# A change to a kernel

A Trainium2 kernel in raw Bass. Each change is traced through the code before it is run; then its result is given, and at the end why.

## The inputs

From the reference program:

~~~python
kernel_name = 'mk_adaln_ffn_d1_seqx_r4_020e3a'
~~~

The reference program's inputs, by name, type and shape:

~~~text
x: float32 [64, 64, 512]
cond_2048: float32 [64, 512]
L0_cond_W_ih: float32 [512, 1536]
L0_cond_W_hh: float32 [512, 1536]
L0_cond_b_ih: float32 [1536]
L0_cond_b_hh: float32 [1536]
L0_ffn_w_gate: float32 [1408, 512]
L0_ffn_w_up: float32 [1408, 512]
L0_ffn_w_down: float32 [512, 1408]
L0_ffn_up_reorder_index: int32 [512]
L0_ffn_down_reorder_index: int32 [1408]
~~~

## The kernel

This version passes the check below. Parts that the changes do not touch are left out, as marked.

~~~python
import struct
from contextlib import ExitStack
import concourse.bass as bass
from concourse import mybir
ALU = mybir.AluOpType
ACT = mybir.ActivationFunctionType
AX = mybir.AxisListType.X
F32 = mybir.dt.float32
BF16 = mybir.dt.bfloat16
F16 = mybir.dt.float16
I16 = mybir.dt.int16
I32 = mybir.dt.int32
P = 128
# ... lines 14 to 23 left out
X_SUMS = 4
# ... lines 25 to 28 left out
ROUND = 1.5 * 2.0 ** 23
COARSE = 2.0 ** 5
GRID_UP = ROUND * COARSE
GRID_ONE = ROUND
GRID_DOWN = ROUND / COARSE
EXP32_MASK = 0x7F800000
HIGH12_MASK = -4096
BK = 16
BUFS = 4
PAIR = 2
SK = 8
W3, WX, W1, W2, W0, W00 = range(6)
W_KINDS = 6
A0, A1, A2, A1H, A3, A2H = range(6)
A_KINDS = 6
LOW_ROWS = (A0, A1, A0, A0, A2, A2, A1H, A3)
LOW_LOADS = ((0, W3, 5), (5, W1, 3))
WHOLE_ROWS = (A0, A1)
WHOLE_LOAD = (W0, 2)
SUM_ROWS = (A1H, A2H, A0, A0, A1H, A0, A1H, A0)
SUM_LOADS = ((0, W2, 2), (2, W3, 6))
HIGH_ONE = 2.0 ** 15
# ... lines 51 to 68 left out
def build(nc, x, cond, w_ih, w_hh, b_ih, b_hh, w_gate, w_up, w_down, up_idx, dn_idx, out):
    B, T, D = x.shape
    I = w_gate.shape[0]
    G3 = 3 * D
    KD = D // P
    KI = I // P
# ... lines 75 to 82 left out
    with ctx:
# ... lines 84 to 98 left out
        ident = sb("ident", [P, P])
# ... lines 100 to 102 left out
        GU, DN, CUT = KD * 2 * I, KI * D, 6 * KD * B
        quantised = sb("quantised", [P, GU + DN + CUT], F16)
# ... lines 105 to 107 left out
        LOW_A, WHOLE_A = 3 * NB * 2 * B // 2, 2 * NB * B // 2
        first_shared = sb("first_shared", [P, LOW_A + WHOLE_A])
        wh = first_shared[:, 0:KD * G3].rearrange("p (k n) -> p k n", k=KD)
        RAW = LOW_A // 3
        SLOTS = 6
# ... lines 113 to 118 left out
        rows = second_shared[:, 0:2 * I + D]
# ... lines 120 to 133 left out
        NBK = D // BK
        SUBS = BK // SK
        UC = G3 // 2 // 2
        OPERANDS = 4
        PB = P // BK
        Q = 32
        WHOLE_KINDS = len(WHOLE_ROWS)
        LOW_SEL = B - SK
        WHOLE_SEL = (WHOLE_KINDS - 1) * SK
        with ExitStack() as ex:
            def esb(name, shape, dt=F32):
                return ex.enter_context(nc.sbuf_tensor(name, shape, dt))
            w_rows = nc.dram_tensor("w_rows", [2 * NBK, SUBS * W_KINDS * SK, G3], F16, kind="Internal").ap()
            scale = esb("scale", [P, OPERANDS])
# ... lines 148 to 164 left out
            ROWS_H, ROWS_X2, ROWS_X0 = range(3)
            H0 = X_SUMS
            pieces = nc.dram_tensor("pieces", [X_SUMS + 1, A_KINDS, SK, NBK * SUBS, B], F16, kind="Internal").ap()
            low_a = first_shared[:, 0:LOW_A].bitcast(F16).rearrange("p (a c s b) -> p a c s b", a=3, c=NBK, s=SUBS)
            whole_a = first_shared[:, LOW_A:].bitcast(F16).rearrange("p (m c b) -> p m c b", m=2, c=NBK)
            LOW_ROWS_IN = 16 * 2 * len(LOW_ROWS)
            FINE_ROWS_IN = LOW_ROWS_IN + 16 * 2 * SUBS * WHOLE_KINDS
            def esem(name):
                return ex.enter_context(nc.semaphore(name))
            x_rows_in = [esem("x_rows_in0"), esem("x_rows_in1")]
            x_turned = esem("x_turned")
            x_copied = esem("x_copied")
            x_placed = esem("x_placed")
            x_summed = esem("x_summed")
            x_out_ok = esem("x_out_ok")
# ... lines 180 to 185 stand in the diff
            def cut(v, link, src, unit, rest, rest_h, piece):
                vt, vs = nc.vector.tensor_tensor, nc.vector.tensor_scalar
                yield link(vs(rest, src, unit, None, ALU.mult))
                yield link(vs(piece[A0], rest, GRID_ONE, GRID_ONE, ALU.add, ALU.subtract))
                yield link(vt(rest, rest, piece[A0], ALU.subtract))
                yield link(nc.vector.tensor_copy(piece[A1H], rest))
                yield link(vt(rest_h, rest, piece[A1H], ALU.subtract))
                yield link(nc.vector.tensor_copy(piece[A2H], rest_h))
                yield link(vs(piece[A1], rest, GRID_DOWN, GRID_DOWN, ALU.add, ALU.subtract))
                yield link(vt(rest, rest, piece[A1], ALU.subtract))
                yield link(nc.vector.tensor_copy(piece[A2], rest))
                yield link(vt(rest, rest, piece[A2], ALU.subtract))
                yield link(nc.vector.tensor_copy(piece[A3], rest))
            CUTS = 11
            PIECES_OUT = 16 * A_KINDS
            def put_pieces(eng, operand, split_a):
                for kind in range(A_KINDS):
                    eng.dma_start(pieces[operand, kind].rearrange("k (g n) b -> n k g b", g=KD),
                                  split_a[:, kind].rearrange("p (g b) -> p g b", b=B)).then_inc(pieces_out, 16)
            def load_low(eng, operand, kinds, slot):
                for r, kind in enumerate(kinds):
                    for u in range(2):
                        at = u * B + r * SK
                        eng.dma_start(low_a[at:at + SK, slot].rearrange("k c s b -> k (c s) b"),
                                      pieces[operand, kind]).then_inc(rows_of_in[slot], 16)
            def load_whole(eng, operand, m, slot):
                for u in range(2):
                    for sub in range(SUBS):
                        for j, kind in enumerate(WHOLE_ROWS):
                            at = u * B + Q + (sub * WHOLE_KINDS + j) * SK
                            eng.dma_start(whole_a[at:at + SK, m],
                                          pieces[operand, kind].rearrange("k (c s) b -> s k c b", s=SUBS)[sub]).then_inc(rows_of_in[slot], 16)
# ... lines 218 to 220 left out
            def load_rows(a, j):
                for s in range(2):
                    t = EXACT + 2 * j + s
                    a.dma_start(x_rows[s * B:(s + 1) * B, j % 2, :], x[:, t:t + 1, :].rearrange("b t d -> b (t d)")).then_inc(x_rows_in[j % 2], 16)
# ... lines 225 to 270 left out
            with ExitStack() as sx:
                def ssb(name, shape, dt=F32):
# ... lines 273 to 281 stand in the diff
                peaks = ssb("peaks", [P, OPERANDS])
                peak = ssb("peak", [OPERANDS, 1])
# ... lines 284 to 291 left out
                first_split = ssb("first_split", [P, 2, A_KINDS, KD * B], F16)
                first_rest = ssb("first_rest", [P, 2, KD * B])
                id_z = ssem("id_z")
                id_ok = ssem("id_ok")
                raw_in = [ssem(f"raw_in{n}") for n in range(CHUNKS)]
# ... lines 297 to 299 left out
                pks = ssem("pks")
                pk = ssem("pk")
# ... lines 302 to 313 stand in the diff
                plain_sum = ssem("plain_sum")
                plain_ok = ssem("plain_ok")
                first_turned = ssem("first_turned")
                first_cut = ssem("first_cut")
                ps_k = psum[:, 0, :]
# ... lines 319 to 333 stand in the diff
                            sp.dma_start(raw[:, n, :], w_src[n // KD][n % KD * P:(n % KD + 1) * P, :]).then_inc(raw_in[n], 16)
                            if n == 1:
                                sp.dma_start(x_flat[0:B, 0:EXACT * D], x[:, 0:EXACT, :].rearrange("b t d -> b (t d)")).then_inc(x_max_in, 16)
                                sp.dma_start(x_flat[B:2 * B, 0:D], cond[:, :]).then_inc(x_max_in, 16)
                        for m, b_dram in enumerate((b_ih, b_hh)):
                            for half in range(2):
# ... lines 340 to 405 stand in the diff
                        def link(ins):
                            n[0] += 1
                            ins.then_inc(pk, 1)
                            v.wait_ge(pk, n[0])
                        made = [0]
                        def const(ins):
                            made[0] += 1
                            ins.then_inc(consts, 1)
# ... lines 414 to 418 left out
                        v.wait_ge(id_ok, 1)
                        eights = ident[:].rearrange("p (n k) -> p n k", k=SK)
                        for sub in range(SUBS):
                            nc.vector.tensor_copy(low_sel[:, :, LOW_SEL + sub * B:LOW_SEL + sub * B + SK], eights[:, sub::SUBS, :])
                            for part in range(2):
                                at = WHOLE_SEL + part * B + Q + sub * WHOLE_KINDS * SK
                                nc.vector.tensor_copy(whole_sel[:, :, at:at + SK], eights[:, sub::SUBS, :])
                        for sub in range(SUBS):
                            k = slice(sub * SK, (sub + 1) * SK)
                            at = sub * B // SK
# ... lines 429 to 431 left out
                            at = (Q + sub * WHOLE_KINDS * SK) // SK
# ... lines 433 to 456 left out
                        v.wait_ge(max_done, CHUNKS)
# ... lines 458 to 466 left out
                        nc.vector.tensor_scalar(spread[:], ident[0:OPERANDS, 0:OPERANDS], power[:], None, ALU.mult).then_inc(spread_ok, 1)
# ... lines 468 to 475 left out
                        def cut_link(ins):
                            cuts[0] += 1
                            ins.then_inc(first_cut, 1)
                            v.wait_ge(first_cut, cuts[0])
                        v.wait_ge(first_turned, 1)
                        for j, src in enumerate((turned_x[0], turned_h0)):
                            for _ in cut(v, cut_link, src, scale[:, 2 + j:3 + j], first_rest[:, 0], first_rest[:, 1],
# ... lines 483 to 503 stand in the diff
                            if c < PLAIN:
                                v.wait_ge(plain_sum, c + 1)
                                for at, (tile, part) in enumerate(zip(ps_plain[c % 2], (slice(0, 2 * HALF), slice(2 * HALF, 3 * HALF)))):
                                    nc.vector.tensor_tensor(gates_plain[:, c, part], tile, bias[:, 0, part], ALU.add).then_inc(plain_ok, 1)
                    @block.tensor
                    def _(pe):
                        pe.wait_ge(id_ok, 1)
                        pe.wait_ge(pks, 6)
                        nc.tensor.transpose(ps_k[0:OPERANDS, 0:P], peaks[:], ident[:]).then_inc(peak_turned, 1)
# ... lines 513 to 521 left out
                        for j in range(PLAIN // 2):
                            for n in range(2 * KD):
                                at = (X_SUMS + 2 * j) * D + n * P
                                last = nc.tensor.transpose(ps_turn[j][:, n * B:(n + 1) * B], x_flat[0:B, at:at + P], ident[0:B, 0:B])
                            last.then_inc(plain_turned, 1)
                        for k in range(KD):
                            pe.wait_ge(raw_in[k], 16)
                        pe.wait_ge(pk, SCALE_LINKS)
# ... lines 530 to 541 left out
            with ExitStack() as sx:
                def ssb(name, shape, dt=F32):
                    return sx.enter_context(nc.sbuf_tensor(name, shape, dt))
                def ssem(name):
                    return sx.enter_context(nc.semaphore(name))
# ... lines 547 to 552 left out
                gates_x = ssb("ex_gates_x", [P, 3, 2 * UC])
                gates_h = ssb("ex_gates_h", [P, 2 * UC])
# ... lines 555 to 557 left out
                spare = tmp[:].rearrange("p n c -> p (n c)")
                a_rest = spare[:, TEMPS * HALF - 2 * KD * B:TEMPS * HALF - KD * B].rearrange("p (i j b) -> p i j b", i=2, j=2)
                a_rest2 = spare[:, TEMPS * HALF - KD * B:].rearrange("p (k b) -> p k b", k=KD)
# ... lines 561 to 563 left out
                wsc = ssb("wsc", [P, 2, 2])
                idx_b = spare[:, 0:D + I].bitcast(I32)
# ... lines 566 to 574 stand in the diff
                colno_ok = ssem("colno_ok")
                counting = ssem("counting")
# ... lines 577 to 592 left out
                q_ok = ssem("q_ok")
                qt_ok = ssem("qt_ok")
# ... lines 595 to 600 stand in the diff
                turned = ssem("turned_h")
                cut_h = ssem("cut_h")
# ... lines 603 to 612 left out
                gates_ok = [ssem("gates_x"), ssem("gates_h")]
# ... lines 614 to 620 left out
                FIRST = P // BK
# ... lines 622 to 664 left out
                def pair_blocks(eng, block, first, last=NBK):
                    with eng.Fori(first, last) as c:
                        for m in range(2):
                            block(c, m)
# ... lines 669 to 671 left out
                with nc.Block() as block:
                    @block.sync
                    def _(sp):
# ... lines 675 to 699 left out
                        def load(t, m, c, buf):
                            n = stage_of(t, m)
                            fine = len(STAGES[n]) == 2
                            sp.wait_ge(run_ok[1], emptied(t, m, c))
                            src = w_rows[bass.ds(c + m * NBK, 1)].rearrange("a r n -> r (a n)")
                            for part in range(2):
                                own = src[:, part * 2 * UC:(part + 1) * 2 * UC].rearrange("(s r) n -> s r n", s=SUBS)
                                for row, kind, kinds in LOW_LOADS if fine else SUM_LOADS:
                                    to = low_w[part * B + row * SK:part * B + (row + kinds) * SK, buf, :]
                                    sp.dma_start(to.rearrange("p (s n) -> p s n", s=SUBS),
                                                 own[:, kind * SK:(kind + kinds) * SK].rearrange("s r n -> r s n")).then_inc(w_in[buf], 16)
                                if fine:
                                    for sub in range(SUBS):
                                        kind, kinds = WHOLE_LOAD
                                        at = part * B + Q + sub * kinds * SK
                                        for bq in range(2):
                                            sp.dma_start(whole_w[at:at + kinds * SK, buf, :, bq, :],
                                                         own[sub, kind * SK:(kind + kinds) * SK].rearrange("r (h c) -> r h c", h=2)
                                                         ).then_inc(whole_in[buf], 16)
                        def pair_load(t):
                            return lambda c, m: load(t, m, c, m)
# ... lines 721 to 726 left out
                                             state[half * B:(half + 1) * B, :]).then_inc(state_out, 16)
                        for half in range(2):
# ... lines 729 to 745 stand in the diff
                                sp.wait_ge(hot_ok, block_no(2, 0, 0) + 1)
                                load_low(sp, 1, LOW_ROWS, ROWS_X0)
                        load_whole(sp, 1, 0, ROWS_X0)
                        sum_blocks(sp, sum_load(2, 0), 4 * BUFS, 4 * BUFS)
                        for m in range(2):
                            load(1, m, 0, m)
# ... lines 752 to 783 left out
                    def _(pool):
                        nc.gpsimd.memset(low_hot[:, 0, 0, 0:1], 0.0).then_inc(hot_ok, 1)
                        nc.gpsimd.iota(colno_i[:], pattern=[[P, KI]], base=0, channel_multiplier=1).then_inc(colno_ok, 1)
                        def make(t, m, c, buf, slot):
# ... lines 788 to 800 left out
                            nc.gpsimd.tensor_tensor(
                                low_hot[:, buf].rearrange("p (s k) b -> p s k b", s=SUBS),
                                low_a[:, slot, bass.ds(c, 1), :, :].rearrange("p a s b -> p (a s) b").unsqueeze(2).to_broadcast([P, SUBS, SK, B]),
                                sum_mask[:].unsqueeze(1).unsqueeze(3).to_broadcast([P, SUBS, SK, B]),
                                ALU.mult).then_inc(hot_ok, 1)
                        def pair_hots(t):
                            def both(c, m):
                                make(t, m, c, m, (ROWS_X0, ROWS_H)[m])
# ... lines 809 to 818 stand in the diff
                            need(pool, gathered, 32 * tile)
                            for m, w in enumerate((w_gate, w_up)):
# ... lines 821 to 826 left out
                        pool.wait_ge(hot_ok, block_no(1, 1, NBK - 1) + 2)
# ... lines 828 to 830 left out
                        for t in range(FINE, EXACT):
# ... lines 832 to 835 left out
                            elif t == COUNT_AT + 1:
                                for tile in range(SLOTS, KI):
                                    gather(tile)
                    def picked(n, rows):
                        return psum[rows, SEL_BANKS[n % SELS], 0:KD * B].rearrange("p (g b) -> p g b", b=B)
                    def pick_of(t, n):
# ... lines 842 to 849 stand in the diff
                            a.wait_ge(gates_ok[0], 2 * X_SUMS)
                            a.wait_ge(gates_ok[1], 2 * (t + 1))
# ... lines 852 to 871 left out
                        def bases(t):
                            def base(c, m):
                                for u in range(2):
                                    a.wait_ge(run_ok[u], block_no(t, m, c) - 1 + AHEAD[u])
                                    for bq in range(2):
                                        last = nc.scalar.activation(whole_w[u * B:u * B + Q, m, 1, bq, :],
                                                                    run[m][u][(2 + bq) * Q:(3 + bq) * Q, :], ACT.Copy, scale=1.0 / HIGH_ONE)
                                    last.then_inc(base_a[u], 1)
                            for m in range(2):
                                a.wait_ge(run_ok[1], emptied(t, m, 0))
                                for u in range(2):
                                    own = slice(u * B, u * B + Q)
# ... lines 884 to 890 stand in the diff
                                a.wait_ge(run_ok[1], emptied(t, 0, c))
                                for k in range(SK):
                                    last = nc.scalar.activation(low_hot[:, buf, k::SK, :],
                                                                low_a[:, ROWS_X2, bass.ds(c, 1), :, :].rearrange("p a s b -> p (a s) b"),
                                                                ACT.Copy, scale=sum_scale[:, k:k + 1])
# ... lines 896 to 898 left out
                        def values(src, cols, m, done):
                            a.wait_ge(max_ok, 2 * (done + 1))
                            nc.scalar.activation(wval[:, cols], src, ACT.Copy, scale=wsc[:, m, 0:1]).then_inc(val_ok, 1)
                            nc.scalar.activation(wvb[:, cols], src, ACT.Copy, scale=wsc[:, m, 1:2]).then_inc(val_ok, 1)
# ... lines 903 to 910 left out
                        def copy_out(dst, first, blocks, bank, done):
                            a.wait_ge(qt_ok, done + 1)
                            for b in range(blocks):
                                last = nc.scalar.activation(dst(b), psq[bank][:, b * P:(b + 1) * P], ACT.Copy,
                                                            scale=cnt_s[:, first + b:first + b + 1])
                            last.then_inc(evac_ok, 1)
                        def tile_out(tile):
                            if tile < KI:
                                for m in range(2):
                                    at = (tile + m * KI) * P
                                    copy_out(lambda b: qgu[:, b, at:at + P], 0, KD, m, 2 * tile + m)
                            else:
                                at = (tile - KI) * P
                                for c, (o, w) in enumerate(CH):
                                    copy_out(lambda b: qdn[:, o // P + b, at:at + P], KD + o // P, w // P, c, turned_by(tile) + c)
                        def quantise(t):
                            tiles = TILES_OF.get(t, ())
                            for tile in tiles:
                                tile_values(tile)
                                if tile - 1 in tiles:
# ... lines 931 to 937 stand in the diff
                        a.wait_ge(run_ok[1], block_no(3, 0, 0) + BUFS)
                        for k in range(KD):
                            a.dma_start(w_x[:, k, :], w_ih[k * P:(k + 1) * P, :]).then_inc(w_x_in, 16)
# ... lines 941 to 945 left out
                        for buf in range(2):
                            a.wait_ge(x_stored[buf], 16 * X_PAIRS)
                    @block.tensor
                    def _(pe):
                        nc.tensor.matmul(psum[:, 0, 0:UC], zeros[:], zero_row[:], start=True, stop=True).then_inc(run_ok[1], BUFS)
# ... lines 951 to 953 left out
                        def pair_chain(t):
                            rows = [slice(u * B, (u + 1) * B) for u in range(2)]
# ... lines 956 to 961 left out
                            def add_low(m, u, kk):
                                for j in range(4):
                                    at = (kk // SK * 2 + j // 2) * UC
# ... lines 965 to 1093 left out
                        for t in range(FINE):
# ... lines 1095 to 1101 left out
                            pe.wait_ge(gates_ok[0], 2 * X_ORDER.index(t) + 2)
# ... lines 1103 to 1112 left out
                    def _(v):
                        def cut_later():
                            n = [0]
                            def link(ins):
                                n[0] += 1
# ... lines 1118 to 1126 stand in the diff
                            def link(ins):
                                n[0] += 1
                                ins.then_inc(cut_h, 1)
                                v.wait_ge(cut_h, n[0])
# ... lines 1131 to 1147 left out
                        def first_bases(t):
                            for m in range(2):
                                v.wait_ge(run_ok[1], emptied(t, m, 0))
                                for u in range(2):
                                    nc.vector.memset(whole_w[u * B:u * B + Q, m, 0, :, :], 0.0).then_inc(base_v[u], 1)
# ... lines 1153 to 1163 left out
                            def link(ins):
                                n[0] += 1
                                ins.then_inc(counting, 1)
                                v.wait_ge(counting, n[0])
# ... lines 1168 to 1188 left out
                        def quantise_tail(cols, done, turned_before):
# ... lines 1190 to 1195 left out
                            v.wait_ge(round_ok, done + 1)
                            need(v, qt_ok, turned_before)
                            nc.vector.scalar_tensor_tensor(wq[:, cols], wgrid[:, cols], GRID_FLOOR,
                                                           wval[:, cols], ALU.max, ALU.subtract).then_inc(q_ok, 1)
                        def quantise(t):
                            for tile in TILES_OF.get(t, ()):
                                if tile < KI:
# ... lines 1203 to 1205 left out
                                    for m in range(2):
                                        at = tile + m * KI
# ... lines 1208 to 1210 left out
                                else:
                                    n, done = tile - KI, quantised_by(tile)
                                    v.wait_ge(dn_in, 16)
                                    at = n + 2 * KI
                                    quantise_head(raw_dn[:, n * I:(n + 1) * I], dn_used, wcol[:, at:at + 1], 0, done)
                                    quantise_tail(slice(0, I), done, turned_by(tile))
                        def scale_rows():
                            v.wait_ge(wscale_ok, 2 * KI + KD)
                            nc.vector.tensor_tensor(wcol[:, KI:2 * KI], wcol[:, KI:2 * KI], used[:, KD:KD + KI], ALU.mult).then_inc(wcol_ok, 1)
# ... lines 1220 to 1229 stand in the diff
                            dst = gates_h[:] if m else gates_x[:, x_slot(t), :]
                            for u in range(2):
                                v.wait_ge(run_ok[u], block_no(t, m, NBK - 1) + 1 + AHEAD[u])
# ... lines 1233 to 1242 left out
                        def elementwise(t):
                            n = [0]
                            made = {}
                            def put(ins, name=None):
                                n[0] += 1
                                ins.then_inc(el, 1)
# ... lines 1249 to 1469 left out
                            yield from fma(state[:], one_z, made["one_z"], num, bh, bl, zh, streams[0], "state", state_ok)
                            assert n[0] == EL_OPS, n[0]
                        v.wait_ge(h0_in, 32)
                        for t in range(FINE):
                            if t > 0:
# ... lines 1475 to 1487 stand in the diff
                            cut_state(t)
                            place_second(t)
                            if t == COUNT_AT:
                                nc.vector.tensor_copy(ident16[:], ident[:]).then_inc(ident16_ok, 1)
# ... lines 1492 to 1510 left out
            def ssem(name):
                return sx.enter_context(nc.semaphore(name))
# ... lines 1513 to 2035 left out
~~~

## The check

Each version is built for the chip and then run in the instruction-level simulator with its race detector on. The run must end, and the outputs must be finite and agree with the reference within bounds. A version can fail by a data race, a semaphore race, a deadlock, NaN or inf, wrong values, a read of memory that it has not written, or a refusal by the build. The simulator fills memory that was never written with NaN and refuses most reads of bytes that still belong to an earlier tile.

## Change 1, to the kernel above

~~~diff
--- before.py
+++ after.py
@@ -180,6 +180,66 @@
             x_stored = [esem("x_stored0"), esem("x_stored1")]
             x_cleared = esem("x_cleared")
             pieces_out = esem("pieces_out")
+            split_link = esem("split_link")
+            scaled = esem("scaled")
+            rest_ok = esem("rest_ok")
+            w3_ok = esem("w3_ok")
+            moved = [esem("moved0"), esem("moved1")]
+            moved_second = [esem("moved_second0"), esem("moved_second1")]
+            split_ok = esem("split_ok")
+            CHUNKS = 2 * KD
+            CHUNK_ORDER = [m * KD + k for k in range(KD) for m in range(2)]
+            FIRST_CHUNKS = 2
+            SPLIT_LINKS = 7
+            SPLIT_OPS = 9
+            w_src = (w_ih, w_hh)
+            split = quantised[:].rearrange("p (n j c) -> p n j c", n=2, j=W_KINDS)
+            def write_kind(eng, job, kind, done):
+                n = CHUNK_ORDER[job]
+                to = w_rows[n * PB:(n + 1) * PB].rearrange("q (s j k) n -> j (q s) k n", s=SUBS, j=W_KINDS)
+                eng.dma_start(to[kind], split[:, job % 2, kind, :]).then_inc(done[job % 2], 16)
+            def cut_done(job, link):
+                return SPLIT_LINKS * job + 1 + link
+            def write_first_kinds(sp, job):
+                for kind, link in ((W0, 1), (W1, 3), (W2, 5)):
+                    sp.wait_ge(split_link, cut_done(job, link))
+                    write_kind(sp, job, kind, moved)
+            def write_second_kinds(pool, job):
+                pool.wait_ge(split_link, cut_done(job, 6))
+                write_kind(pool, job, W00, moved_second)
+                pool.wait_ge(w3_ok, job + 1)
+                write_kind(pool, job, W3, moved_second)
+                pool.wait_ge(split_ok, job + 1)
+                write_kind(pool, job, WX, moved_second)
+            def scale_chunk(job, src, left):
+                m = CHUNK_ORDER[job] // KD
+                for u in range(2):
+                    nc.scalar.activation(left[:, u * 2 * UC:(u + 1) * 2 * UC].rearrange("p (h g c) -> p h g c", h=2, g=3),
+                                         src.rearrange("p (g h u c) -> p u h g c", g=3, h=2, u=2)[:, u], ACT.Copy,
+                                         scale=scale[:, m:m + 1]).then_inc(scaled, 1)
+            def copy_w3(a, job, left):
+                a.wait_ge(rest_ok, job + 1)
+                nc.scalar.activation(split[:, job % 2, W3, :], left, ACT.Copy).then_inc(w3_ok, 1)
+            def split_chunk(v, job, left):
+                mine = split[:, job % 2]
+                n = [SPLIT_LINKS * job]
+                def link(ins):
+                    n[0] += 1
+                    ins.then_inc(split_link, 1)
+                    v.wait_ge(split_link, n[0])
+                v.wait_ge(scaled, 2 * (job + 1))
+                if job >= 2:
+                    for done in (moved, moved_second):
+                        v.wait_ge(done[job % 2], 16 * 3 * (job // 2))
+                yield link(nc.vector.tensor_scalar(mine[:, W0, :], left, GRID_ONE, GRID_ONE, ALU.add, ALU.subtract))
+                yield link(nc.vector.tensor_tensor(left, left, mine[:, W0, :], ALU.subtract))
+                yield link(nc.vector.tensor_scalar(mine[:, W1, :], left, GRID_DOWN, GRID_DOWN, ALU.add, ALU.subtract))
+                yield link(nc.vector.tensor_tensor(left, left, mine[:, W1, :], ALU.subtract))
+                yield link(nc.vector.tensor_copy(mine[:, W2, :], left))
+                yield nc.vector.tensor_tensor(left, left, mine[:, W2, :], ALU.subtract).then_inc(rest_ok, 1)
+                yield link(nc.vector.tensor_scalar(mine[:, W00, :], mine[:, W0, :], GRID_UP, GRID_UP, ALU.add, ALU.subtract))
+                yield link(nc.vector.tensor_tensor(mine[:, WX, :], mine[:, W0, :], mine[:, W00, :], ALU.subtract))
+                yield nc.vector.tensor_tensor(mine[:, WX, :], mine[:, WX, :], mine[:, W1, :], ALU.add).then_inc(split_ok, 1)
             rows_of_in = [esem(f"rows_of_in{n}") for n in range(3)]
             turned_x = [psum[:, 2, 0:KD * B], psum[:, 7, 0:KD * B], psum[:, 7, KD * B:2 * KD * B], psum[:, 6, 0:KD * B]]
             turned_h0 = psum[:, 5, 0:KD * B]
@@ -273,9 +333,7 @@
                     return sx.enter_context(nc.sbuf_tensor(name, shape, dt))
                 def ssem(name):
                     return sx.enter_context(nc.semaphore(name))
-                CHUNKS = 2 * KD
                 raw = ssb("raw_w", [P, CHUNKS, G3])
-                split = quantised[:].rearrange("p (n j c) -> p n j c", n=2, j=W_KINDS)
                 rest = ssb("w_rest", [P, 2, G3])
                 x_flat = ssb("peak_tile", [P, EXACT * D])
                 mxs = ssb("mxs", [P, CHUNKS])
@@ -302,12 +360,6 @@
                 peak_turned = ssem("peak_turned")
                 spread_ok = ssem("spread_ok")
                 spread_mm = ssem("spread_mm")
-                scaled = ssem("scaled")
-                rest_ok = ssem("rest_ok")
-                w3_ok = ssem("w3_ok")
-                moved = [ssem("moved0"), ssem("moved1")]
-                moved_second = [ssem("moved_second0"), ssem("moved_second1")]
-                split_ok = ssem("split_ok")
                 bias_in = ssem("bias_in")
                 plain_turned = ssem("plain_turned")
                 plain_copied = ssem("plain_copied")
@@ -319,15 +371,8 @@
                 assert PLAIN == 2
                 ps_turn = [psum[:, 1, :]]
                 ps_plain = [[psum[:, 3, 0:2 * HALF], psum[:, 4, 0:HALF]], [psum[:, 5, 0:2 * HALF], psum[:, 0, 0:HALF]]]
-                w_src = (w_ih, w_hh)
                 SCALE_LINKS = 7
-                SPLIT_LINKS = 7
                 with nc.Block() as block:
-                    def write_kind(eng, n, kind, done):
-                        rows = w_rows[n * PB:(n + 1) * PB].rearrange("q (s j k) n -> j (q s) k n", s=SUBS, j=W_KINDS)
-                        eng.dma_start(rows[kind], split[:, n % 2, kind, :]).then_inc(done[n % 2], 16)
-                    def cut_done(n, link):
-                        return SPLIT_LINKS * n + SCALE_LINKS + 1 + link
                     @block.sync
                     def _(sp):
                         for n in range(CHUNKS):
@@ -340,66 +385,46 @@
                                 sp.dma_start(bias[half * B:(half + 1) * B, m, :].rearrange("p (g c) -> p g c", g=3),
                                              b_dram.rearrange("(a g s c) -> a s g c", a=1, g=3, s=2)[:, half].to_broadcast([B, 3, HALF])
                                              ).then_inc(bias_in, 16)
-                        for n in range(CHUNKS):
-                            if n < 2:
-                                sp.wait_ge(first_cut, CUTS * (n + 1))
-                                put_pieces(sp, (0, H0)[n], first_split[:, n])
-                            for kind, link in ((W0, 1), (W1, 3), (W2, 5)):
-                                sp.wait_ge(pk, cut_done(n, link))
-                                write_kind(sp, n, kind, moved)
+                        for n in range(2):
+                            sp.wait_ge(first_cut, CUTS * (n + 1))
+                            put_pieces(sp, (0, H0)[n], first_split[:, n])
+                        write_first_kinds(sp, 0)
+                        sp.wait_ge(pieces_out, 2 * PIECES_OUT)
+                        load_low(sp, H0, LOW_ROWS, ROWS_H)
+                        write_first_kinds(sp, 1)
+                        load_whole(sp, H0, 1, ROWS_H)
                         for buf in range(2):
                             for done in (moved, moved_second):
-                                sp.wait_ge(done[buf], 16 * 3 * KD)
+                                sp.wait_ge(done[buf], 16 * 3)
                     @block.gpsimd
                     def _(pool):
                         nc.gpsimd.memset(ident[:], 0.0).then_inc(id_z, 1)
                         pool.wait_ge(id_z, 1)
                         nc.gpsimd.affine_select(out=ident[:], in_=ident[:], compare_op=ALU.not_equal, fill=1.0,
                                                 base=0, pattern=[[-1, P]], channel_multiplier=1).then_inc(id_ok, 1)
-                        for n in range(CHUNKS):
-                            pool.wait_ge(pk, cut_done(n, 6))
-                            write_kind(pool, n, W00, moved_second)
-                            pool.wait_ge(w3_ok, n + 1)
-                            write_kind(pool, n, W3, moved_second)
-                            pool.wait_ge(split_ok, n + 1)
-                            write_kind(pool, n, WX, moved_second)
+                        for job in range(FIRST_CHUNKS):
+                            write_second_kinds(pool, job)
                     @block.scalar
                     def _(a):
-                        def scale_rows(n):
-                            a.wait_ge(raw_in[n], 16)
-                            for u in range(2):
-                                nc.scalar.activation(rest[:, n % 2, u * 2 * UC:(u + 1) * 2 * UC].rearrange("p (h g c) -> p h g c", h=2, g=3),
-                                                     raw[:, n, :].rearrange("p (g h u c) -> p u h g c", g=3, h=2, u=2)[:, u], ACT.Copy,
-                                                     scale=scale[:, n // KD:n // KD + 1]).then_inc(scaled, 1)
+                        a.wait_ge(id_ok, 1)
+                        for m in range(2):
+                            for part in range(2):
+                                own = slice(part * B, part * B + Q)
+                                for bq in range(2):
+                                    nc.scalar.activation(whole_a[own, m, :, bq * Q:(bq + 1) * Q], ident[own, own].unsqueeze(1).to_broadcast([Q, NBK, Q]),
+                                                         ACT.Copy, scale=HIGH_ONE)
                         for j in range(PLAIN // 2):
                             a.wait_ge(plain_turned, j + 1)
                             nc.scalar.activation(plain_t[:, 2 * j:2 * j + 2].rearrange("p t k b -> p (t k b)"), ps_turn[j], ACT.Copy).then_inc(plain_copied, 1)
                         a.wait_ge(pk, SCALE_LINKS)
-                        for n in range(2):
-                            scale_rows(n)
-                        for n in range(CHUNKS):
-                            a.wait_ge(rest_ok, n + 1)
-                            nc.scalar.activation(split[:, n % 2, W3, :], rest[:, n % 2, :], ACT.Copy).then_inc(w3_ok, 1)
-                            a.wait_ge(w3_ok, n + 1)
-                            if n + 2 < CHUNKS:
-                                scale_rows(n + 2)
-                            if n == 2:
-                                a.wait_ge(pieces_out, PIECES_OUT)
-                                load_low(a, 0, LOW_ROWS, ROWS_X0)
-                            elif n == 3:
-                                load_whole(a, 0, 0, ROWS_X0)
-                            elif n == 4:
-                                a.wait_ge(pieces_out, 2 * PIECES_OUT)
-                                load_low(a, H0, LOW_ROWS, ROWS_H)
-                            elif n == 5:
-                                load_whole(a, H0, 1, ROWS_H)
-                            elif n >= CHUNKS - 2:
-                                m = n - (CHUNKS - 2)
-                                for part in range(2):
-                                    own = slice(part * B, part * B + Q)
-                                    for bq in range(2):
-                                        nc.scalar.activation(whole_a[own, m, :, bq * Q:(bq + 1) * Q], ident[own, own].unsqueeze(1).to_broadcast([Q, NBK, Q]),
-                                                             ACT.Copy, scale=HIGH_ONE)
+                        for job in range(FIRST_CHUNKS):
+                            a.wait_ge(raw_in[CHUNK_ORDER[job]], 16)
+                            scale_chunk(job, raw[:, CHUNK_ORDER[job], :], rest[:, job, :])
+                        a.wait_ge(pieces_out, PIECES_OUT)
+                        load_low(a, 0, LOW_ROWS, ROWS_X0)
+                        copy_w3(a, 0, rest[:, 0, :])
+                        load_whole(a, 0, 0, ROWS_X0)
+                        copy_w3(a, 1, rest[:, 1, :])
                     @block.vector
                     def _(v):
                         n = [0]
@@ -483,21 +508,9 @@
                                          [first_split[:, j, kind] for kind in range(A_KINDS)]):
                                 pass
                             assert cuts[0] == CUTS * (j + 1)
-                        for c in range(CHUNKS):
-                            mine, left = split[:, c % 2], rest[:, c % 2, :]
-                            v.wait_ge(scaled, 2 * (c + 1))
-                            if c >= 2:
-                                for done in (moved, moved_second):
-                                    v.wait_ge(done[c % 2], 16 * 3 * (c // 2))
-                            link(nc.vector.tensor_scalar(mine[:, W0, :], left, GRID_ONE, GRID_ONE, ALU.add, ALU.subtract))
-                            link(nc.vector.tensor_tensor(left, left, mine[:, W0, :], ALU.subtract))
-                            link(nc.vector.tensor_scalar(mine[:, W1, :], left, GRID_DOWN, GRID_DOWN, ALU.add, ALU.subtract))
-                            link(nc.vector.tensor_tensor(left, left, mine[:, W1, :], ALU.subtract))
-                            link(nc.vector.tensor_copy(mine[:, W2, :], left))
-                            nc.vector.tensor_tensor(left, left, mine[:, W2, :], ALU.subtract).then_inc(rest_ok, 1)
-                            link(nc.vector.tensor_scalar(mine[:, W00, :], mine[:, W0, :], GRID_UP, GRID_UP, ALU.add, ALU.subtract))
-                            link(nc.vector.tensor_tensor(mine[:, WX, :], mine[:, W0, :], mine[:, W00, :], ALU.subtract))
-                            nc.vector.tensor_tensor(mine[:, WX, :], mine[:, WX, :], mine[:, W1, :], ALU.add).then_inc(split_ok, 1)
+                        for c in range(FIRST_CHUNKS):
+                            for _ in split_chunk(v, c, rest[:, c, :]):
+                                pass
                             if c == 0:
                                 v.wait_ge(bias_in, 64)
                                 nc.vector.tensor_tensor(bias_sum[:], bias[:, 0, 0:2 * HALF], bias[:, 1, 0:2 * HALF], ALU.add)
@@ -566,9 +579,20 @@
                 idx_f = spare[:, D + I:D + 2 * I]
                 equal = spare[:, D + 2 * I:D + 2 * I + I // 2].bitcast(F16)
                 LATER = (2, 1, 3)
-                SPLIT = A_KINDS * KD * B // 2
-                later_split = [spare[:, n * SPLIT:(n + 1) * SPLIT].bitcast(F16).rearrange("p (a c) -> p a c", a=A_KINDS) for n in range(len(LATER))]
-                later_rest = [spare[:, 3 * SPLIT + n * KD * B:3 * SPLIT + (n + 1) * KD * B] for n in range(2)]
+                assert A_KINDS * KD * B // 2 == 2 * UC
+                later_split = [gates_x[:, n, :].bitcast(F16).rearrange("p (a c) -> p a c", a=A_KINDS) for n in range(len(LATER))]
+                later_rest = [gates_h[:, n * KD * B:(n + 1) * KD * B] for n in range(2)]
+                more_raw = [spare[:, n * G3:(n + 1) * G3] for n in range(2)]
+                more_rest = [spare[:, (2 + n) * G3:(3 + n) * G3] for n in range(2)]
+                MORE = range(FIRST_CHUNKS, CHUNKS)
+                JOB_SLOTS = SPLIT_OPS // 3
+                LATER_FROM = JOB_SLOTS * (len(MORE) + 1) + 1
+                UNROLLED = 24
+                PIECES_AT = (18, 20, 22)
+                def job_slot(job):
+                    return JOB_SLOTS * (job - FIRST_CHUNKS + 1)
+                def job_at(slot):
+                    return next((job for job in MORE if job_slot(job) == slot), None)
                 colno_i = ssb("colno_i", [P, KI], I32)
                 colno = ssb("colno", [P, KI])
                 idx_in = ssem("idx_in")
@@ -595,6 +619,7 @@
                 evac_ok = ssem("evac_ok")
                 wcol_ok = ssem("wcol_ok")
                 ident16_ok = ssem("ident16_ok")
+                more_in = [ssem("more_in0"), ssem("more_in1")]
                 w_x_in = ssem("w_x_in")
                 h0_in = ssem("ex_h0_in")
                 later_cut = ssem("later_cut")
@@ -729,17 +754,25 @@
                             sp.dma_start(state[half * B:(half + 1) * B, :], cond[:, half * HALF:(half + 1) * HALF]).then_inc(h0_in, 16)
                         with nc.allow_non_contiguous_dma(reason="index columns, 6 KB"):
                             sp.dma_start(dcol[:], dn_idx.rearrange("(c p) -> p c", p=P)).then_inc(dcol_in, 16)
-                        for c in range(2):
+                        for c in range(UNROLLED):
                             for m in range(2):
+                                if c >= PB and c % PB == 0:
+                                    for done in (moved, moved_second):
+                                        sp.wait_ge(done[m], 16 * 3 * (c // PB + 1))
                                 load(0, m, c, m)
-                        for n, t in enumerate(LATER):
-                            sp.wait_ge(later_cut, CUTS * (n + 1))
-                            put_pieces(sp, t, later_split[n])
-                            for m in range(2):
-                                load(0, m, 2 + n, m)
+                                job = job_at(2 * c + m - JOB_SLOTS)
+                                if job is not None:
+                                    write_first_kinds(sp, job)
+                            if c in PIECES_AT:
+                                n = PIECES_AT.index(c)
+                                sp.wait_ge(later_cut, CUTS * (n + 1))
+                                put_pieces(sp, LATER[n], later_split[n])
                         sp.wait_ge(pieces_out, PIECES_OUT * (2 + len(LATER)))
                         load_low(sp, 2, SUM_ROWS, ROWS_X2)
-                        pair_blocks(sp, pair_load(0), 2 + len(LATER))
+                        for m in range(2):
+                            for done in (moved, moved_second):
+                                sp.wait_ge(done[m], 16 * 3 * KD)
+                        pair_blocks(sp, pair_load(0), UNROLLED)
                         for c in range(4 * BUFS):
                             load(2, 0, c, sum_buf(c))
                             if c == 2 * BUFS - 1:
@@ -809,10 +842,14 @@
                             pool.wait_ge(rows_of_in[ROWS_X0], FINE_ROWS_IN * (t + 1))
                             if t == 0:
                                 pool.wait_ge(rows_of_in[ROWS_H], FINE_ROWS_IN)
-                            for c in range(FIRST if t else 0):
+                            first = FIRST if t else UNROLLED
+                            for c in range(first):
                                 for m in range(2):
                                     both(c, m)
-                            pair_blocks(pool, both, FIRST if t else 0)
+                                    job = job_at(2 * c + m - JOB_SLOTS)
+                                    if t == 0 and job is not None:
+                                        write_second_kinds(pool, job)
+                            pair_blocks(pool, both, first)
                         def gather(tile):
                             if tile >= SLOTS:
                                 pool.wait_ge(val_ok, 2 * quantised_by(tile - SLOTS + 1))
@@ -842,8 +879,6 @@
                         return (n // 2, n % 2) if t < FINE else (n, 0)
                     @block.scalar
                     def _(a):
-                        for j in range(2):
-                            load_rows(a, j)
                         def x_window(t):
                             pairs = window_of(t)
                             steps = range(2 * pairs[0], 2 * pairs[-1] + 2)
@@ -884,7 +919,31 @@
                                     for bq in range(2):
                                         last = nc.scalar.activation(whole_w[own, m, 1, bq, :], zero_row[own, :], ACT.Copy)
                                     last.then_inc(base_a[u], 1)
-                            pair_blocks(a, base, 1)
+                            if t > 0:
+                                pair_blocks(a, base, 1)
+                                return
+                            for c in range(1, UNROLLED):
+                                for m in range(2):
+                                    base(c, m)
+                                    slot = 2 * (c - 1) + m
+                                    job = job_at(slot - 2)
+                                    if job is not None:
+                                        copy_w3(a, job, more_rest[job % 2])
+                                    job = job_at(slot + JOB_SLOTS - 1)
+                                    if job is not None:
+                                        more_scaled(job)
+                            pair_blocks(a, base, UNROLLED)
+                        def load_more(job):
+                            n = CHUNK_ORDER[job]
+                            a.dma_start(more_raw[job % 2], w_src[n // KD][n % KD * P:(n % KD + 1) * P, :]).then_inc(more_in[job % 2], 16)
+                        def more_scaled(job):
+                            a.wait_ge(more_in[job % 2], 16 * (job // 2))
+                            if job - 2 in MORE:
+                                a.wait_ge(w3_ok, job - 1)
+                            scale_chunk(job, more_raw[job % 2], more_rest[job % 2])
+                            if job + 2 in MORE:
+                                a.wait_ge(scaled, 2 * (job + 1))
+                                load_more(job + 2)
                         def x_one_hots(t):
                             def make(c, buf):
                                 a.wait_ge(hot_ok, block_no(t, 0, c) + 1)
@@ -931,7 +990,11 @@
                                     tile_out(tile - 1)
                             if tiles:
                                 tile_out(tiles[-1])
+                        for job in MORE[:2]:
+                            load_more(job)
                         bases(0)
+                        for j in range(2):
+                            load_rows(a, j)
                         x_one_hots(2)
                         place(1)
                         bases(1)
@@ -1118,9 +1181,8 @@
                                 ins.then_inc(later_cut, 1)
                                 v.wait_ge(later_cut, n[0])
                             for at, t in enumerate(LATER):
-                                for _ in cut(v, link, turned_x[t], scale[:, 2:3], later_rest[0], later_rest[1],
-                                             [later_split[at][:, kind] for kind in range(A_KINDS)]):
-                                    pass
+                                yield from cut(v, link, turned_x[t], scale[:, 2:3], later_rest[0], later_rest[1],
+                                               [later_split[at][:, kind] for kind in range(A_KINDS)])
                                 assert n[0] == CUTS * (at + 1)
                         def cut_state(t):
                             n = [CUTS * (t - 1)]
@@ -1220,10 +1282,23 @@
                             v.wait_ge(cols_t, 1)
                             nc.vector.tensor_copy(trow[0:NCOL, :], psT[0:NCOL, 0:P]).then_inc(trow_ok, 1)
                         def chain_bases(t):
+                            jobs, later = None, cut_later()
                             for c in range(1, NBK):
                                 for m in range(2):
                                     for u in range(2):
                                         next_base(t, m, c, u)
+                                    slot = 2 * (c - 1) + m
+                                    if t > 0:
+                                        continue
+                                    job = job_at(slot)
+                                    if job is not None:
+                                        assert jobs is None or next(jobs, None) is None
+                                        jobs = split_chunk(v, job, more_rest[job % 2])
+                                    for _ in range(3):
+                                        if slot >= LATER_FROM:
+                                            next(later, None)
+                                        elif jobs is not None:
+                                            next(jobs, None)
                         def by_half(tile):
                             return tile.rearrange("p (g u c) -> p u g c", g=3, u=2)
                         def gate_values(t, m):
@@ -1475,13 +1550,13 @@
                                 cut_state(t)
                                 place_second(t)
                             first_bases(t)
+                            chain_bases(t)
                             if t == 0:
-                                cut_later()
-                            chain_bases(t)
+                                v.wait_ge(pieces_out, PIECES_OUT * (2 + len(LATER)))
                             for m in range(2):
                                 gate_values(t, m)
                             if t == 0:
-                                v.wait_ge(pieces_out, PIECES_OUT * (2 + len(LATER)))
+                                v.wait_ge(w3_ok, CHUNKS)
                             finish(elementwise(t))
                             gate_values(t + FINE, 0)
                         for t in range(FINE, EXACT):
~~~

### Trace

1. Hunks in order.
- Outer scope: `split_link`, `scaled`, `rest_ok`, `w3_ok`, `moved`, `moved_second`, `split_ok` become long-lived. New helpers split one weight chunk per "job", ordered by `CHUNK_ORDER`.
- Stage 1: only jobs 0 and 1 are split. SP issues the H0 row loads; ScalarE writes the identity part of `whole_a` early.
- Stage 2 buffers: `later_split` moves to `gates_x`, `later_rest` to `gates_h`; `more_raw` and `more_rest` sit in `spare`. New `more_in`.
- SP, Pool and ScalarE unroll blocks 0 to 23 of t=0 and interleave jobs 2 to 7.
- VectorE interleaves the splits and later cuts in `chain_bases(0)`; the `pieces_out` wait moves earlier and a `w3_ok` wait is added.
- `load_rows` moves behind `bases(0)`.

2. Sizes. `s * B:(s + 1) * B` over 128 partitions gives B=64. The new assert `6*KD*B//2 == 2*UC` holds for every D: 192*KD on the left, and G3/2 = 192*KD on the right. The unrolled 24 blocks with waits at c=8, 16 and a total of 16*3*KD before the loop fit D=512: KD=4, NBK=32, G3=1536, UC=384, CHUNKS=8. `split` is `quantised` as 2x6x1536, so 12*I+1536=18432 and I=1408.

3. Does each job carry the rows read? `CHUNK_ORDER` = 0,4,1,5,2,6,3,7. Block (c, m) reads row c+32m, in chunk 4m+c//8, which is job 2*(c//8)+m. Parity of the job equals m, so `moved[m]` is the right semaphore.

4. Stage 1. ScalarE scales jobs 0 and 1 after `raw_in[0]` and `raw_in[4]`; `scale` is covered by `pk` 7. Links restart at 0 on `split_link`, and `cut_done` drops SCALE_LINKS to match. Old `pk` waits for splits are all replaced. SP ends on `moved` 48 and `moved_second` 48: three DMAs of 16 per parity. Correct.

5. `a.wait_ge(pieces_out, PIECES_OUT)` waits for 96 while SP may already have issued the second six DMAs on the same semaphore. Could the second group fill the count? By the Trainium skill's DMA page, completion is not FIFO per issuing engine, so on silicon a mix is conceivable. The removed code had exactly this overlap: its second `put_pieces` was not held behind the scalar wait either (VectorE's chunk 2 only waited for chunk 0's moves). The change brings the two groups closer together, but the kind of wait is unchanged. This stays a small residual risk. The SP wait for 192 is the total of both groups and is sound.

6. Row counts: `load_low` 16 DMAs and `load_whole` 8 give 384 = 256+128 = FINE_ROWS_IN, on ROWS_X0 from ScalarE and ROWS_H from SP. Pool waits for both. The early `whole_a` activations follow `id_ok` and write partitions 0-31 and 64-95, while `load_whole` writes from u*64+32 upward: disjoint.

7. Split schedule. JOB_SLOTS=3, job slots are 3, 6, 9, 12, 15, 18. Three `next` calls per slot run nine operations in slots 3-5, 6-8, and so on. At the next start the tenth `next` returns None, so the assert holds. LATER_FROM=22; 33 cuts finish in slots 22 to 32, of 62 slots.

8. ScalarE schedule. `more_scaled(2)` at slot 1, job 3 at slot 4, job 4 at slot 7, job 7 at slot 16. `copy_w3(2)` at slot 5, job 3 at slot 8, job 7 at slot 20. Job 4 waits `more_in[0]` 32 and `w3_ok` 3; job 2's copy at slot 5 supplies the 3. `load_more(4)` overwrites `more_raw[0]` only after `scaled` 6. Overwriting `more_rest[0]` is safe, as VectorE's last use of it raised `rest_ok` before `copy_w3(2)`.

9. Could SP, Pool and VectorE block one another? Slot k needs PE block k; load step s needs block s-2. For job 2, SP at step 6 waits for split_link 16, 18, 20. Count 20 is its sixth link, `W00`, the seventh operation, in slot 5. Slot 5 needs block 5, whose load (step 5), hots (step 5) and bases (slot 3) precede the waits. Pool at step 6 waits for link 21, `w3_ok` 3 and `split_ok` 3, all in slot 5. ScalarE's copy at slot 5 needs `rest_ok` 3, given in slot 4. No cycle. The last job, 7, is at slot 18, written at step 21: same pattern.

10. Reuse of `split`. Job 4 at slot 9 waits for 96 on both parity-0 semaphores; job 2's six DMAs were issued at step 6. Job 6 waits for 144. ScalarE's W3 write is behind `rest_ok`, hence behind those waits.

11. DRAM read after write. At c=8 SP waits 96 on each parity, at c=16 144, before the loop 192. Job 4 may already have incremented at step 12, but it was cut only after VectorE saw 96, so these increments cannot stand in for job 2's. The first two are closed by `sp.wait_ge(done[m], 16 * 3 * (c // PB + 1))`, the third by `sp.wait_ge(done[m], 16 * 3 * KD)`.

12. `spare`. Four 1536-column views end at column 6144. TEMPS and HALF are left out, so that total cannot be formed. The index views overlap them, as they overlapped the old `later_split`. Elementwise at t=0 writes `tmp` after `v.wait_ge(w3_ok, CHUNKS)`, ScalarE's last read of `more_rest`; `more_raw` reads precede through `scaled`.

13. `gates_x`/`gates_h`. SP's DMAs read `later_split` at c=18, 20, 22, after later_cut 11, 22, 33. `gate_values(0, ...)` writes these tiles only after pieces_out 480 = 96*5. SP issues the last group at c=22, needing no gate. `later_rest` takes columns 0-511 of 768; all its operations are linked.

14. PSUM. The later cuts read `turned_x[1..3]` in banks 7, 7, 6 while PE runs t=0. Before the change, PE blocks 0 and 1 could already run beside `cut_later`, as they needed only `first_bases`. `run[m][u]` has no c index, so later blocks write the same run tiles. Whether the left-out chain touches banks 6 or 7 is not printed; nothing shown does so.

15. The tail of `quantised` is used by `cut_state(1)` (reserved as CUT) and equals `split[:, 1, W00]`. Job 7's DMA is awaited by SP before block 24's load, which `gate_values(0)` follows through `run_ok`. Ordered.

16. `load_rows` now follows `bases(0)`, which needs only t=0 of the chain. The visible users are later x windows. PE's x waits are left out.

17. Operands: F16 bitcasts give 1536 = 6x256 elements; `make` already took Python integers for t=1; `more_scaled` is defined before `bases(0)` is called. Eleven more semaphores live in stage 2, no visible limit problem.

18. Weighing: no certain fault. The riskiest new access is reading `w_rows` in the chain that produces it, closed by the `moved`/`moved_second` waits at c=8, 16 and before the loop. Residual doubt lies in TEMPS, banks 6/7 and the 96 wait. The forecast is a pass.

Verdict before the run: it passes the check (chance of passing: 80 in 100).

### Result

The version failed with a semaphore race.

~~~text
SemaphoreRace: Activation (I-161) waits for semaphore $112 pieces_out >= 96, which can be met by SP (I-67) (incremented it to 16), SP (I-68) (incremented it to 32), SP (I-69) (incremented it to 48), SP (I-70) (incremented it to 64), SP (I-71) (incremented it to 80), SP (I-72) (incremented it to 96) and also by SP (I-69) (incremented it to 48), SP (I-70) (incremented it to 64), SP (I-71) (incremented it to 80), SP (I-72) (incremented it to 96), SP (I-74) (incremented it to 112), SP (I-75) (incremented it to 128): on hardware the wait may pass after either.
~~~

## Trying a fix

Step 5 found it: Activation's (I-161) `a.wait_ge(pieces_out, PIECES_OUT)` needs 96, and SP's second group (I-74, I-75, to 112 and 128) is ordered after neither that wait nor the first group (I-67 to I-72). The wait must take the stage's full 192.

~~~diff
--- before.py
+++ after.py
@@ -421,5 +421,5 @@
                             a.wait_ge(raw_in[CHUNK_ORDER[job]], 16)
                             scale_chunk(job, raw[:, CHUNK_ORDER[job], :], rest[:, job, :])
-                        a.wait_ge(pieces_out, PIECES_OUT)
+                        a.wait_ge(pieces_out, 2 * PIECES_OUT)
                         load_low(a, 0, LOW_ROWS, ROWS_X0)
                         copy_w3(a, 0, rest[:, 0, :])
~~~

The two groups give 2 * 96 = 192 in this stage, and later `pieces_out` increments follow SP's own wait for 192, so no other set can meet the count. No deadlock appears: both cuts precede VectorE's splits, and SP issues both groups before its first split wait. The job waits on `moved` look ordered. A fault in the unprinted lines, over `spare` or banks 6 and 7, could still have been hidden. Chance of passing: 77 in 100.

The patched version passed the check.

The run confirms that a wait for 192 removes the race in the simulator; the patched version was not run on a chip. The patch cures the fault, since 192 is all that the block issues on `pieces_out`. It gives up an overlap: `load_low(a, 0, LOW_ROWS, ROWS_X0)` now waits for H0's pieces too. An SP wait for 96 between the two `put_pieces` calls is another place to mend, which no run tested.

## Why change 1 failed

The deciding rule is on the Trainium skill's DMA page: two DMAs in flight that share one semaphore can fill each other's count. Before the change the wait came behind `rest_ok` 3, which VectorE gave only after `moved[0]` reached 48, by DMAs that SP issued behind the first group. Likely that chain protected it, as a semaphore increment lands only after every earlier write of that SDMA engine. A chip can be harmed too (not run).

The trace in hindsight. Step 5 reached the place and dismissed it: "the kind of wait is unchanged. This stays a small residual risk." Its "The removed code had exactly this overlap" is true of the two groups in flight, but not of where the wait stood. It had noted that "VectorE's chunk 2 only waited for chunk 0's moves". The second group does not wait for those moves to complete, but they sit behind the first group on SP, and ScalarE's old wait came after them. In the new code the wait precedes `copy_w3(a, 0, ...)`, so ScalarE has seen no `rest_ok` before it.

Listing what ScalarE has observed before each wait would have shown it. The step also let the passing code vouch for the wait, and called a mix merely "conceivable", though the cited page reports early completions of a later DMA filling the count. Step 18 then weighed it as doubt, not as a fault. The passing run bears out the forecast of a pass for everything but this wait.

To carry over. When a wait for part of a shared DMA semaphore's total is moved earlier, list what the waiting engine had observed before it in the old place; if later DMAs on that semaphore are ordered neither after the wait nor after the increments it counts, the partial count alone does not prove that the first group has landed. Then wait for the total of all that can be issued by then, hold the later DMAs behind the first group's completion, or keep another observation that already proves it.
